# A change to a kernel

A Trainium2 kernel in raw Bass. Each change is traced through the code before it is run; then its result is given, and at the end why.

## The inputs

The reference program's inputs, by name, type and shape:

~~~text
x: float32 [16, 64, 512]
ctx_4096: float32 [16, 64, 512]
pos_BxS2: int32 [16, 64]
mask_BxSxS2_ik0: int32 [16, 64, 64]
L0_xattn_Wq: float32 [64, 64]
L0_xattn_bq: float32 [64]
L0_xattn_Wk: float32 [64, 64]
L0_xattn_bk: float32 [64]
L0_xattn_Wv: float32 [64, 64]
L0_xattn_bv: float32 [64]
L0_xattn_Wo: float32 [64, 64]
L0_xattn_bo: float32 [64]
L0_ffn_Wg: float32 [1376, 512]
L0_ffn_Wu: float32 [1376, 512]
L0_ffn_Wd: float32 [512, 1376]
L0_ffn_ag: float32 [1376]
L0_ffn_au: float32 [1376]
L0_ffn_ad: float32 [512]
L1_xattn_Wq: float32 [512, 4096]
L1_xattn_Wk: float32 [512, 1024]
L1_xattn_Wv: float32 [512, 1024]
L1_xattn_Wo: float32 [4096, 512]
L1_ffn_gate_w: float32 [512, 8]
L1_ffn_expert_w: float32 [8, 512, 512]
~~~

## The kernel

This version passes the check below. Parts that the changes do not touch are left out, as marked.

~~~python
from contextlib import ExitStack
import concourse.bass as bass
import numpy as np
from concourse import mybir
F32 = mybir.dt.float32
F32R = mybir.dt.float32r
I32 = mybir.dt.int32
U32 = mybir.dt.uint32
ALU = mybir.AluOpType
ACT = mybir.ActivationFunctionType
AX_X = mybir.AxisListType.X
P = 128
BATCH, SEQ, E = 16, 64, 512
TT = BATCH * SEQ // P
EC = E // P
# ... lines 16 to 25 left out
HEADS, KVH, HD = 32, 8, 128
GRP = HEADS // KVH
QC = GRP * HD
KVC = 2 * HD
# ... lines 30 to 32 left out
CAP = BATCH * SEQ
# ... lines 34 to 38 left out
def shape_constants():
# ... lines 40 to 42 left out
    c[:, C_HM:C_HH] = (p[:, None] % SEQ) // WD == np.arange(WH)
    c[:, C_HH:C_BAND] = (p[:, None] % (SEQ // 2)) // WD == np.arange(WH // 2)
# ... lines 45 to 61 left out
def live(n, total):
    return not isinstance(n, int) or 0 <= n < total
# ... lines 64 to 75 left out
def mm3(nc, out, l_hi, l_lo, r_hi, r_lo, first, last):
    nc.tensor.matmul(out, l_hi, r_hi, start=first, stop=False)
    nc.tensor.matmul(out, l_hi, r_lo, start=False, stop=False)
    return nc.tensor.matmul(out, l_lo, r_hi, start=False, stop=last)
# ... lines 80 to 84 left out
def allocator(nc, stack):
    def sb(name, shape, dt=F32):
        return stack.enter_context(nc.sbuf_tensor(name, shape, dt))
    def sem(name):
        return stack.enter_context(nc.semaphore(name))
    return sb, sem
def norm_stats(nc, vec, src, tiles, stats, mv, veps, sem_stats, sem_aggr, sem_veps, loaded=None):
# ... lines 92 to 100 left out
    nc.vector.tensor_scalar(veps[:, some], mv[:, some, 1], EPS, None, ALU.add).then_inc(sem_veps, 1)
class NormedRows:
# ... lines 103 to 106 left out
    def __init__(self, nc, sh, st, name, rows):
        sem = allocator(nc, st)[1]
        self.nc, self.sh = nc, sh
        self.stats, self.mv, self.veps, self.std, self.rstd, self.spare = sh.norm_buffers
        self.rows = rows
        (self.counted, self.aggregated, self.eps_added, self.rooted, self.inverted, self.normed, self.transposed,
         self.high_done, self.low_done) = (sem(name + x) for x in
                                           ("_counted", "_aggregated", "_eps_added", "_rooted", "_inverted",
                                            "_normed", "_transposed", "_high", "_low"))
    def give_credits(self, gp):
        self.nc.gpsimd.memset(self.spare[:, 0:1], 0.0).then_inc(self.transposed, 2)
        self.nc.gpsimd.memset(self.spare[:, 1:2], 0.0).then_inc(self.low_done, 1)
    def await_credits(self, vec):
        vec.wait_ge(self.transposed, 2)
        vec.wait_ge(self.low_done, 1)
# ... lines 122 to 127 left out
    def aggregate(self, vec, t, slot):
# ... lines 129 to 131 left out
        self.nc.vector.tensor_scalar(self.veps[:, one], self.mv[:, one, 1], EPS, None, ALU.add).then_inc(self.eps_added, 1)
    def root(self, act, t, slot):
        one = slice(slot, slot + 1)
        act.wait_ge(self.eps_added, t + 1)
        self.nc.scalar.activation(self.std[:, one], self.veps[:, one], ACT.Sqrt).then_inc(self.rooted, 1)
    def normalise(self, vec, t, slot):
# ... lines 138 to 141 left out
        self.nc.vector.tensor_scalar(self.row(t, slot).unsqueeze(1), self.sh.X[:, bass.ds(t, 1), :], self.mv[:, one, 0],
                                     self.rstd[:, one], ALU.subtract, ALU.mult).then_inc(self.normed, 1)
    def row(self, t, slot):
        return self.rows[t if len(self.rows) == TT else slot]
    def transpose(self, pe, t, slot, bank):
        pe.wait_ge(self.normed, t + 1)
        for c in range(EC):
            last = self.nc.tensor.transpose(bank[:, c * P:(c + 1) * P], self.row(t, slot)[:, c * P:(c + 1) * P],
                                            self.sh.const[:, C_ID:C_HM])
        last.then_inc(self.transposed, 1)
    def high(self, act, t, bank):
        act.wait_ge(self.transposed, t + 3)
        self.nc.scalar.activation(self.sh.NTh[:, :, bass.ds(t * P, P)], bank.rearrange("p (c n) -> p c n", c=EC),
                                  ACT.Copy).then_inc(self.high_done, 1)
    def low(self, vec, t, bank):
        vec.wait_ge(self.high_done, t + 1)
        tok = bass.ds(t * P, P)
        self.nc.vector.tensor_tensor(self.sh.NTl[:, :, tok], bank.rearrange("p (c n) -> p c n", c=EC),
                                     self.sh.NTh[:, :, tok].bitcast(F32), ALU.subtract).then_inc(self.low_done, 1)
    def several_by_vector(self, vec, tiles, banks):
        first, end = tiles[0], tiles[-1] + 1
        for t in range(first, end + 2):
# ... lines 164 to 170 left out
            if t >= first + 2:
                self.low(vec, t - 2, banks[t % 2])
# ... lines 173 to 180 left out
    def several_by_tensor(self, pe, tiles, banks):
        for t in tiles:
            if t >= 2:
                pe.wait_ge(self.low_done, t)
            self.transpose(pe, t, t % 2, banks[t % 2])
def window_attention(nc, sh, d, norm, ffn):
    UNITS = TT * UNITS_PER_TILE
    STEPS = (-4, UNITS + 6, 8, UNITS_PER_TILE)
    HH = WH // 2
    FIRST = 2
    with ExitStack() as st:
# ... lines 192 to 198 left out
        wrow = sb("wa_wrow", [SEQ, 4, SEQ])
        brow = sb("wa_brow", [4, SEQ])
# ... lines 201 to 212 left out
        wo = sb("wa_wo", [P, HH, P])
        blank = sb("wa_blank", [P, E])
        exact_id, exact_band = sb("wa_exact_id", [P, P], F32R), sb("wa_exact_band", [P, BLK], F32R)
        SC = sh.PS[:, 0:2, 0:256]
        OH = sh.PS[:, 2:6, 0:2 * HH * BLK]
        CT = [sh.PS[:, 0, :], sh.PS[:, 1, :]]
        VT = sh.PS[:, 6, 0:256]
        AO = sh.PS[:, 6, 256:256 + UNIT_T]
        PJ = sh.PS[:, 7, :]
# ... lines 222 to 229 left out
        S = {x: sem("wa_" + x) for x in names}
        with nc.Block() as block:
# ... lines 232 to 253 left out
            def _(pe):
# ... lines 255 to 259 left out
                for b2 in range(2):
                    half = slice(b2 * SEQ, (b2 + 1) * SEQ)
                    for i in range(4):
                        nc.tensor.matmul(PJ[half, i * SEQ:(i + 1) * SEQ], wrow[:, i, :], ident[:SEQ, :SEQ], start=True, stop=True)
                    last = nc.tensor.matmul(PJ[half, 4 * SEQ:4 * SEQ + 4], brow[:], ident[:4, :4], start=True, stop=True)
# ... lines 265 to 271 left out
                def step(n, u, t):
                    q = u % 4
                    if live(t + 1, TT):
                        if q == 0:
                            if not isinstance(t, int) or t >= 0:
                                pe.wait_ge(S["v_ready"], t + 1)
                            if not isinstance(t, int) or t >= 2:
                                pe.wait_ge(norm.low_done, t - 1)
# ... lines 280 to 288 left out
                    if q == 3 and live(t - 2, TT - 1):
                        if live(t + 1, TT):
                            pe.wait_ge(S["v_ready"], t + 2)
                        else:
                            pe.wait_ge(norm.low_done, t - 1)
# ... lines 294 to 313 left out
                    if live(n, UNITS):
                        for b2 in range(2):
                            nc.tensor.matmul(SC[:, b2, :], exact_id[:], exact_band[:].unsqueeze(1).broadcast_to([P, 256 // BLK, BLK]),
                                             start=True, stop=False)
                        for g in range(2):
                            for i in range(4):
                                for b2 in range(2):
                                    rows = slice(b2 * SEQ, (b2 + 1) * SEQ)
                                    blk = 8 * q + 2 * i + g
                                    last = nc.tensor.matmul(
                                        SC[i * KEYS:(i + 1) * KEYS, b2, g * P:(g + 1) * P],
# ... lines 325 to 335 left out
                    if live(m, UNITS):
# ... lines 337 to 342 left out
                        for h in range(HH):
                            last = nc.tensor.matmul(AO, wo[:, h, :], oh[:, (u - 5) % 2, h, :], start=h == 0, stop=h == HH - 1)
                        last.then_inc(S["ao_mm"], 1)
                    m = n - 4
                    if live(m, UNITS):
                        for g in range(2):
                            for quarter in range(4):
                                for i in range(4):
                                    rows = slice(i * KEYS, (i + 1) * KEYS)
                                    chan = slice(quarter * 32, (quarter + 1) * 32)
                                    b2, half = quarter // 2, quarter % 2
                                    out = OH[chan, i, :].rearrange("p (h g t) -> p h g t", h=HH, g=2)[:, :, g, :]
                                    last = nc.tensor.matmul(out, vt[rows, u % 2, g, chan],
                                                            pt[rows, u % 2, b2, g, half * HH * BLK:(half + 1) * HH * BLK],
# ... lines 357 to 368 left out
            def _(vec):
# ... lines 370 to 379 left out
                for b2 in range(2):
                    half = slice(b2 * SEQ, (b2 + 1) * SEQ)
                    nc.vector.tensor_copy(wT[half, :, half], PJ[half, 0:4 * SEQ].rearrange("p (i c) -> p i c", i=4))
                nc.vector.tensor_copy(bias[:], PJ[:, 4 * SEQ:4 * SEQ + 4]).then_inc(S["w_ready"], 1)
                vec.wait_ge(S["w_ready"], 1)
                for h in range(HH):
                    last = nc.vector.tensor_scalar(wo[:, h, :], wT[:, 3, :], hh4[:, h:h + 1], None, ALU.mult)
                last.then_inc(S["wo_ready"], 1)
                def normalise(t, slot):
# ... lines 389 to 391 left out
                    nc.vector.tensor_scalar(xn[:, slot:slot + 1, :], sh.X[:, one, :], mv[:, one, 0], rstd[:, one],
                                            ALU.subtract, ALU.mult).then_inc(S["normed"], 1)
                normalise(0, 0)
                def step(n, u, t):
# ... lines 396 to 431 left out
                    if live(m, UNITS):
# ... lines 433 to 435 left out
                        nc.vector.scalar_tensor_tensor(x, AO.rearrange("p (a e) -> p a e", a=1), bias[:, 3:4], x,
                                                       ALU.add, ALU.add).then_inc(S["x_added"], 1)
                    if q == 3 and live(t - 2, TT - 1):
                        norm.low(vec, t - 2, PJ)
                    for c in context_due(n):
                        vec.wait_ge(S["ct_hi"], c + 1)
                        tok = slice(c * P, (c + 1) * P)
                        nc.vector.tensor_tensor(sh.CTl[:, :, tok], CT[c % 2].rearrange("p (c n) -> p c n", c=EC),
                                                sh.CTh[:, :, tok].bitcast(F32), ALU.subtract).then_inc(S["ct_lo"], 1)
                unrolled(vec, step, *STEPS)
            @block.gpsimd
            def _(gp):
# ... lines 448 to 457 left out
                def step(n, u, t):
                    m, w = n - 1, (u - 1) % 4
                    if live(m, UNITS):
                        gp.wait_ge(S["maxed"], m + 1)
                        s = sm[:, w, :, :]
                        nc.gpsimd.tensor_tensor(s, s, mx[:, w, :].unsqueeze(2).broadcast_to([P, 16, KEYS]),
                                                ALU.subtract).then_inc(S["subbed"], 1)
# ... lines 465 to 472 left out
            def _(act):
# ... lines 474 to 484 left out
                def step(n, u, t):
# ... lines 486 to 499 left out
                    if q == 1 and live(t - 2, TT - 1):
                        norm.root(act, t - 2, slot)
# ... lines 502 to 522 left out
                    if q == 3 and live(t - 2, TT - 1):
                        norm.high(act, t - 2, PJ)
# ... lines 525 to 568 left out
def gated_ffn(nc, sh, d, norm, ffn, next_norm, cross, spent):
    HALF = TT * P // 2
    STEPS = (0, 4, 10, IT + 2, 2, 2)
    with ExitStack() as st:
# ... lines 573 to 584 left out
        T = [sh.PS[:, 0, :], sh.PS[:, 1, :]]
        G, U = sh.PS[:, 2, :], sh.PS[:, 3, :]
        D = sh.PS[:, 4:8, :]
        names = ("columns d_scaled g_tr u_tr d_tr g_hi u_hi d_hi g_split u_split d_split "
                 "g_mm u_mm silu gated h_hi h_split d_mm added cleared").split()
        S = {x: sem("ff_" + x) for x in names}
        with nc.Block() as block:
# ... lines 592 to 613 left out
            def _(pe):
# ... lines 615 to 622 left out
                def inner(out, wT, slot, half, w):
                    tok = slice(half * HALF, (half + 1) * HALF)
                    for c in range(EC):
                        cols = slice(c * P, c * P + w)
                        last = mm3(nc, out[:w, :], wT[0][:, slot, cols], wT[1][:, slot, cols],
                                   sh.NTh[:, c, tok], sh.NTl[:, c, tok], c == 0, c == EC - 1)
                    return last
                def down(i, slot, tiles, w):
                    for t in tiles:
                        if not isinstance(i, int) or 8 * i + t >= 4:
                            pe.wait_ge(S["added"], 8 * i + (t - 3))
                        tok = slice(t * P, (t + 1) * P)
                        mm3(nc, D[:, t % 4, :], hh[:w, slot, tok], hl[:w, slot, tok],
                            dT[0][:w, slot, :], dT[1][:w, slot, :], True, True).then_inc(S["d_mm"], 1)
                def step(s, u, j):
# ... lines 638 to 673 left out
                    if live(i, IT):
# ... lines 675 to 677 left out
                        if isinstance(i, int) and i == 0:
                            pe.wait_ge(norm.low_done, TT + 1)
# ... lines 680 to 689 left out
            def _(act):
                def high(bank, wT, slot, w, tr, done, free):
                    act.wait_ge(*tr)
                    if free:
                        act.wait_ge(*free)
                    src, dst = bank.rearrange("p (c n) -> p c n", c=EC), wT[0][:, slot, :].rearrange("p (c n) -> p c n", c=EC)
                    nc.scalar.activation(dst[:, :, :w], src[:, :, :w], ACT.Copy).then_inc(S[done], 1)
# ... lines 697 to 708 left out
                norm.root(act, TT - 1, (TT - 1) % 2)
                def step(s, u, j):
                    i = s - 1
                    past = not isinstance(s, int)
                    if isinstance(i, int) and i == 0:
                        norm.high(act, TT - 1, D[:, 3, :])
# ... lines 715 to 721 left out
                    if live(s, IT):
                        high(T[0], gT, u, width(s), (S["g_tr"], s + 1), "g_hi",
# ... lines 724 to 727 left out
                    if live(s, IT):
                        high(T[1], uT, u, width(s), (S["u_tr"], s + 1), "u_hi",
# ... lines 730 to 740 left out
            def _(vec):
# ... lines 742 to 746 left out
                def low(bank, wT, slot, w, hi, done):
                    vec.wait_ge(*hi)
                    src = bank.rearrange("p (c n) -> p c n", c=EC)[:, :, :w]
                    hi_part, dst = (x[:, slot, :].rearrange("p (c n) -> p c n", c=EC)[:, :, :w] for x in wT)
                    nc.vector.tensor_tensor(dst, src, hi_part.bitcast(F32), ALU.subtract).then_inc(S[done], 1)
# ... lines 752 to 758 left out
                def add_down(o, tiles):
                    for t in tiles:
                        vec.wait_ge(S["d_mm"], 8 * o + t + 1)
                        nc.vector.tensor_tensor(sh.X[:, t, :], sh.X[:, t, :], D[:, t % 4, :], ALU.add).then_inc(S["added"], 1)
                def step(s, u, j):
                    i, o = s - 1, s - 2
                    past = not isinstance(s, int)
                    if isinstance(i, int) and i == 0:
                        norm.low(vec, TT - 1, D[:, 3, :])
                    if isinstance(s, int) and s == 3:
                        cross.make_cap(vec)
                    if live(s, IT):
                        low(T[0], gT, u, width(s), (S["g_hi"], s + 1), "g_split")
                    if live(o, IT):
                        add_down(o, (0, 1))
                    if live(s, IT):
                        low(T[1], uT, u, width(s), (S["u_hi"], s + 1), "u_split")
# ... lines 776 to 794 left out
            def _(gp):
                gp.sem_clear(spent)
                next_norm.give_credits(gp)
                gp.wait_ge(ffn.scales, 80)
                def h_low(i, slot, half, w):
                    gp.wait_ge(S["h_hi"], 2 * i + half + 1)
                    tok = slice(half * HALF, (half + 1) * HALF)
                    nc.gpsimd.tensor_tensor(hl[:w, slot, tok], hf[:w, half, :], hh[:w, slot, tok].bitcast(F32),
                                            ALU.subtract).then_inc(S["h_split"], 1)
                def step(s, u, j):
# ... lines 805 to 814 left out
                    if live(s - 1, IT):
# ... lines 816 to 818 left out
                        nc.gpsimd.tensor_tensor(dT[1][:w, 1 - u, :], dad[:w, :], dT[0][:w, 1 - u, :].bitcast(F32),
                                                ALU.subtract).then_inc(S["d_split"], 1)
# ... lines 821 to 823 left out
class CrossInputs:
    SPLITS = {10: (0, 1), 11: (2,), 12: (3,)}
    def __init__(self, nc, sh, st, d):
        sb, sem = allocator(nc, st)
        self.nc, self.sh, self.d = nc, sh, d
# ... lines 829 to 831 left out
        self.wo = [sh.W[:, 2:4, part] for part in range(2)]
# ... lines 833 to 852 left out
    def first_loads(self, sp):
# ... lines 854 to 856 left out
        for h2 in range(2):
            sp.dma_start(self.mask[h2 * SEQ:(h2 + 1) * SEQ, :].rearrange("p (b k) -> p b k", k=SEQ),
# ... lines 859 to 867 left out
    def make_cap(self, vec):
# ... lines 869 to 872 left out
        self.nc.vector.tensor_scalar(flat, flat, MASKED, None, ALU.add).then_inc(self.masked, 1)
# ... lines 874 to 890 left out
    def first_low(self, gp, p):
        gp.wait_ge(self.w_hi, p + 1)
        self.nc.gpsimd.tensor_tensor(self.wq[1][:, 0, p, :], self.raw[:, p % 2, :], self.wq[0][:, 0, p, :].bitcast(F32),
                                     ALU.subtract).then_inc(self.w_split, 1)
# ... lines 895 to 897 left out
    def gate_low(self, gp):
        gp.wait_ge(self.gate_hi, 1)
        self.nc.gpsimd.tensor_tensor(self.gw[1][:], self.graw[:], self.gw[0][:].bitcast(F32), ALU.subtract)
def cross_attention(nc, sh, d, norm, next_norm, cross):
    UNITS = KVH * TT
    AHEAD = 8
    PAIR = 2 * P
    STEPS = (-EC, 8, UNITS - AHEAD, UNITS, 16, TT)
    with ExitStack() as st:
        sb, sem = allocator(nc, st)
        ident = sh.const[:, C_ID:C_HM]
        raw, kvraw, wq, cap, cosT, sinT = cross.raw, cross.kvraw, cross.wq, cross.cap, cross.cosT, cross.sinT
        wo = cross.wo
        wkv = [sb(f"ca_wkv{part}", [P, 2, EC, KVC], F32R) for part in ("h", "l")]
        xc, xs, V, sm, kT, pT, K = views(sh.room, 3 * PAIR, 3 * PAIR, 4 * HD, 2 * 4 * SEQ, 2 * PAIR, 2 * P, HD)
        V = V.rearrange("p (a c) -> p a c", a=4)
        sm = sm.rearrange("p (a x k) -> p a x k", a=2, x=4)
        kT = kT.rearrange("p (a k) -> p a k", a=2)
        qT = sh.qT[:].rearrange("p (a h b x) -> p a h b x", a=2, h=2, b=4)
        mx, su, rc = (sb("ca_" + x, [P, 2, 4]) for x in ("mx", "su", "rc"))
        aT = [sb(f"ca_aT{part}", [P, GRP, P], F32R) for part in ("h", "l")]
        QT = sh.PS[:, 0, :]
        KT = sh.PS[:, 1, 0:PAIR]
        KV = sh.PS[:, 2, 0:KVC]
        PP = sh.PS[:, 3, 0:2 * P]
        SC = sh.PS[:, 4, 0:4 * SEQ]
        AV = sh.PS[:, 5:7, 0:2 * P]
        O = sh.PS[:, 7, :]
        names = ("kv_hi kv_split kv_mm kv_copied qk_mm rope_read roped "
                 "sc_mm capped maxed subbed exped summed recip probs pp_mm pp_copied av_mm av_hi av_lo o_mm added").split()
# ... lines 928 to 938 stand in the diff
            return u // 8 % 2
        with nc.Block() as block:
            @block.sync
            def _(sp):
                def load(chunk_loader, g, p, before):
                    sp.wait_ge(S["w_split"], 8 * g + (before - 1))
                    chunk_loader(sp, g, p)
                load(cross.load_o, 0, 2, 6)
                load(cross.load_o, 0, 3, 7)
                with sp.Fori(1, KVH) as g:
                    for p in range(EC):
                        load(cross.load_q, g, p, p)
                        if p == 1:
                            cross.load_kv(sp, g)
                    for p in range(EC):
                        load(cross.load_o, g, p, EC + p)
                for p in range(EC):
                    sp.wait_ge(S["w_split"], 8 * KVH - 1 + p)
                    sp.dma_start(raw[:, p % 2, :], d["experts"][0, p * P:(p + 1) * P, :]).then_inc(cross.raw_loaded[p % 2], 16)
            def split_source(n, u, g):
                w = (u + AHEAD) % 16
                p, par = w % 8, w // 8
                if p < EC:
                    return [(raw[:, p % 2, :], [x[:, par, p, :] for x in wq],
                             (cross.raw_loaded[p % 2], 64 * g + 16 * (p // 2 + 1)))]
                p -= EC
                return [(kvraw[:, p, :], [x[:, par, p, :] for x in wkv], (cross.kv_loaded, 32 * g + 32)),
                        (raw[:, p % 2, :], [x[:, par, p, :] for x in wo],
                         (cross.raw_loaded[p % 2], 64 * g + 32 + 16 * (p // 2 + 1)))]
            @block.tensor
            def _(pe):
                def step(n, u, g):
                    past = not isinstance(n, int)
                    t, j = u % TT, u % 2
                    if live(n, UNITS):
                        par = gp_of(u)
# ... lines 975 to 979 left out
                        for c in range(EC):
                            last = mm3(nc, KV, sh.CTh[:, c, tok], sh.CTl[:, c, tok],
                                       wkv[0][:, par, c, :], wkv[1][:, par, c, :], c == 0, c == EC - 1)
# ... lines 983 to 985 left out
                        if not past and j == 0 and n < TT:
                            pe.wait_ge(norm.low_done, n + 3)
                        if past or n >= 1:
                            pe.wait_ge(S["rope_read"], n)
                        for member in range(2):
                            head = slice((2 * j + member) * HD, (2 * j + member + 1) * HD)
                            for c in range(EC):
                                mm3(nc, QT[:, member * PAIR:(member + 1) * PAIR], wq[0][:, par, c, head], wq[1][:, par, c, head],
# ... lines 994 to 999 left out
                    scores(n, u, g)
                    turn_probs(n, u, g)
                    project(n, u, g)
                    attend(n, u, g)
                def scores(n, u, g):
                    past, j = not isinstance(n, int), u % 2
                    m = n - 2
                    if live(m, UNITS):
                        slot = (u - 2) // 2 % 2
                        pe.wait_ge(S["roped"], n - j)
                        if past or m >= 1:
                            pe.wait_ge(S["capped"], m)
                        for hp in range(2):
                            for b2 in range(2):
                                c0, b = 2 * hp + b2, 2 * j + b2
                                last = nc.tensor.matmul(SC[:, c0 * SEQ:(c0 + 1) * SEQ], qT[:, slot, hp, b, :],
                                                        kT[:, slot, b * SEQ:(b + 1) * SEQ], start=True, stop=True)
                        last.then_inc(S["sc_mm"], 1)
                def turn_probs(n, u, g):
                    past = not isinstance(n, int)
                    m = n - 3
                    if live(m, UNITS):
                        pe.wait_ge(S["probs"], m + 1)
                        if past or m >= 1:
                            pe.wait_ge(S["pp_copied"], m)
                        for hp in range(2):
                            last = nc.tensor.transpose(PP[:, hp * P:(hp + 1) * P],
                                                       sm[:, (u - 3) % 2, 2 * hp:2 * hp + 2, :].rearrange("p b k -> p (b k)"), ident)
                        last.then_inc(S["pp_mm"], 1)
                def project(n, u, g):
                    past, t = not isinstance(n, int), u % TT
                    m = n - 4
                    if live(m, UNITS):
# ... lines 1033 to 1043 stand in the diff
                    past = not isinstance(n, int)
                    m = n - 3
                    if live(m, UNITS):
                        pe.wait_ge(S["pp_copied"], m + 1)
                        if past or m >= 1:
                            pe.wait_ge(S["av_lo"], m)
                        for b2 in range(2):
                            rows = slice(b2 * SEQ, (b2 + 1) * SEQ)
                            last = nc.tensor.matmul(AV[:, b2, :], V[rows, (u - 3) % 4, :], pT[rows, :], start=True, stop=True)
# ... lines 1053 to 1079 stand in the diff
                def high(part):
                    src, dst, loaded = part
                    act.wait_ge(*loaded)
                    return nc.scalar.activation(dst[0], src, ACT.Copy)
                def first_wo_high(chunks):
                    for p in chunks:
                        high(split_source(p - EC, p - EC + 2 * TT, 0)[1]).then_inc(S["w_hi"], 1)
                def step(n, u, g):
                    past = not isinstance(n, int)
                    rows, tiles, banks = rows_due(n)
                    for t in tiles:
                        rows.root(act, t, t % 2)
                    exponential(n, u, g)
                    if not past and n == UNITS - 1:
                        for t in (0, 1):
                            next_norm.root(act, t, t)
                    attended(n, u, g)
                    if live(n, UNITS):
                        act.wait_ge(S["kv_mm"], n + 1)
                        if past or n >= 1:
                            act.wait_ge(S["qk_mm"], n)
                        if past or n >= 4:
                            act.wait_ge(S["av_mm"], n - 3)
                        nc.scalar.activation(K, KV[:, 0:HD], ACT.Copy)
                        nc.scalar.activation(V[:, u % 4, :], KV[:, HD:], ACT.Copy).then_inc(S["kv_copied"], 1)
                    turned(n, u, g)
                    for t in tiles:
                        rows.high(act, t, banks[t % 2])
                    if not past and n == 0:
                        first_wo_high(range(2, EC))
                    if live(n + AHEAD, UNITS + EC):
                        if u % 8 == 0 and (past or n >= 8):
                            act.wait_ge(S["qk_mm"], 8 * g)
                        if u % 8 == 4 and (past or n >= 8):
                            act.wait_ge(S["o_mm"], 8 * g)
                        *kv, q_or_o = split_source(n, u, g + 1)
                        if kv:
                            high(kv[0]).then_inc(S["kv_hi"], 1)
                        high(q_or_o).then_inc(S["w_hi"], 1)
                def exponential(n, u, g):
                    m = n - 3
                    if live(m, UNITS):
                        act.wait_ge(S["subbed"], m + 1)
                        s = sm[:, (u - 3) % 2, :, :]
                        nc.scalar.activation(s, s, ACT.Exp).then_inc(S["exped"], 1)
                def attended(n, u, g):
                    m = n - 4
# ... lines 1127 to 1133 stand in the diff
                    past = not isinstance(n, int)
                    m = n - 3
                    if live(m, UNITS):
                        act.wait_ge(S["pp_mm"], m + 1)
                        if past or m >= 1:
                            act.wait_ge(S["av_mm"], m)
# ... lines 1140 to 1146 stand in the diff
                        high(split_source(p - EC, p - EC + 2 * TT, 0)[0]).then_inc(S["kv_hi"], 1)
                for t in FIRST:
                    norm.high(act, t, rows_due(0)[2][t % 2])
                first_wo_high(range(2))
                pipeline(act, step, 0, *STEPS[1:])
# ... lines 1152 to 1170 stand in the diff
                norm.await_credits(vec)
                norm.several_by_vector(vec, FIRST, rows_due(0)[2])
                vec.wait_ge(cross.masked, 2)
                vec.wait_ge(cross.table_copied, 4)
                def step(n, u, g):
                    past = not isinstance(n, int)
                    rows, tiles, banks = rows_due(n)
                    if tiles:
                        rows.pair_by_vector(vec, tiles)
                    total(n, u, g)
                    attended_low(n, u, g)
                    add(n, u, g)
                    rotate_all(n, u, g)
                    cap_and_max(n, u, g)
                    for tile in tiles:
                        rows.low(vec, tile, banks[tile % 2])
                    if not past and n == UNITS - 2:
                        next_norm.await_credits(vec)
                        next_stats((0, 1))
                    if not past and n == UNITS - 1:
                        vec.wait_ge(S["kv_split"], EC * KVH)
                        next_normal((0, 1))
                def next_stats(tiles):
                    vec.wait_ge(S["added"], UNITS - TT + tiles[-1] + 1)
                    for t in tiles:
                        next_norm.count(vec, t, t % 2)
                    for t in tiles:
                        next_norm.await_count(vec, t)
                        next_norm.aggregate(vec, t, t % 2)
                def next_normal(tiles):
                    for t in tiles:
# ... lines 1202 to 1208 stand in the diff
                        vec.wait_ge(S["exped"], m + 1)
                        nc.vector.reduce_sum(su[:, w, :], sm[:, w, :, :], AX_X).then_inc(S["summed"], 1)
                        vec.wait_ge(S["summed"], m + 1)
                        nc.vector.reciprocal(rc[:, w, :], su[:, w, :]).then_inc(S["recip"], 1)
                def attended_low(n, u, g):
                    m = n - 4
                    if live(m, UNITS):
# ... lines 1216 to 1223 stand in the diff
                    m = n - 5
# ... lines 1225 to 1231 stand in the diff
                        vec.wait_ge(S["qk_mm"], n + 1)
                        if past or n >= 1:
                            vec.wait_ge(S["roped"], n)
                        pair = slice((t - j) * P, (t - j + 2) * P)
                        for x, count, first in ((QT, 2, 0), (KT, 1, 2 * PAIR)) if j else ((QT, 2, 0),):
                            some = slice(first, first + count * PAIR)
                            def rotate(out, out_rows, table, rows):
                                return nc.vector.tensor_tensor(
                                    out[out_rows, some].rearrange("p (m k) -> p m k", m=count),
                                    x[rows, :].rearrange("p (m k) -> p m k", m=count),
                                    table[rows, pair].unsqueeze(1).broadcast_to([rows.stop - rows.start, count, PAIR]), ALU.mult)
                            rotate(xc, slice(0, P), cosT, slice(0, P))
                            rotate(xs, slice(0, HD // 2), sinT, slice(HD // 2, HD))
                            last = rotate(xs, slice(HD // 2, HD), sinT, slice(0, HD // 2))
                        last.then_inc(S["rope_read"], 1)
                def cap_and_max(n, u, g):
                    past, t = not isinstance(n, int), u % TT
                    m, w = n - 2, u % 2
                    if live(m, UNITS):
                        vec.wait_ge(S["sc_mm"], m + 1)
                        if past or m >= 2:
                            vec.wait_ge(S["pp_mm"], m - 1)
                        s = sm[:, w, :, :]
                        nc.vector.scalar_tensor_tensor(
                            s.rearrange("p (h b) k -> p h (b k)", h=2), SC.rearrange("p (h k) -> p h k", h=2), HD ** -0.5,
                            cap[:, (t - 2) % TT, :].unsqueeze(1).broadcast_to([P, 2, P]),
                            ALU.mult, ALU.min).then_inc(S["capped"], 1)
                        vec.wait_ge(S["capped"], m + 1)
                        nc.vector.reduce_max(mx[:, w, :], s, AX_X).then_inc(S["maxed"], 1)
                pipeline(vec, step, *STEPS)
                at(attended_low, UNITS)
# ... lines 1263 to 1284 stand in the diff
                next_norm.give_credits(gp)
                def low(part):
                    src, dst, loaded = part
                    return nc.gpsimd.tensor_tensor(dst[1], src, dst[0].bitcast(F32), ALU.subtract)
                def weights_low(n, u, g):
                    if live(n + AHEAD, UNITS + EC):
                        *kv, q_or_o = split_source(n, u, g + 1)
                        if kv:
                            gp.wait_ge(S["kv_hi"], EC * g + (u % EC + EC + 1))
                            low(kv[0]).then_inc(S["kv_split"], 1)
                        gp.wait_ge(S["w_hi"], n + (AHEAD + 1))
                        low(q_or_o).then_inc(S["w_split"], 1)
                def first_wo_low(chunks):
                    for p in chunks:
                        gp.wait_ge(S["w_hi"], EC + p + 1)
                        low(split_source(p - EC, p - EC + 2 * TT, 0)[1]).then_inc(S["w_split"], 1)
                def step(n, u, g):
                    past = not isinstance(n, int)
                    j = u % 2
                    scale(n, u, g)
                    if past or n != 0:
                        weights_low(n, u, g)
                    if live(n, UNITS):
                        slot = u // 2 % 2
                        gp.wait_ge(S["rope_read"], n + 1)
                        if past or n - j > 2:
# ... lines 1311 to 1314 left out
                        last = nc.gpsimd.tensor_tensor(qT[:, slot, j, :, :].rearrange("p b (m q) -> p m b q", m=2),
                                                       *parts, ALU.add)
                        if j == 1:
                            last = nc.gpsimd.tensor_tensor(kT[:, slot, :], xc[:, 2 * PAIR:], xs[:, 2 * PAIR:], ALU.add)
# ... lines 1319 to 1323 left out
                def scale(n, u, g):
                    m, w = n - 3, (u - 3) % 2
                    if live(m, UNITS):
                        gp.wait_ge(S["recip"], m + 1)
                        s = sm[:, w, :, :]
                        nc.gpsimd.tensor_tensor(s, s, rc[:, w, :].unsqueeze(2).broadcast_to([P, 4, SEQ]),
                                                ALU.mult).then_inc(S["probs"], 1)
                def shift(n, u, g):
                    m, w = n - 2, u % 2
                    if live(m, UNITS):
                        gp.wait_ge(S["maxed"], m + 1)
                        s = sm[:, w, :, :]
                        nc.gpsimd.tensor_tensor(s, s, mx[:, w, :].unsqueeze(2).broadcast_to([P, 4, SEQ]),
                                                ALU.subtract).then_inc(S["subbed"], 1)
                for p in range(EC):
                    gp.wait_ge(S["kv_hi"], p + 1)
                    low(split_source(p - EC, p - EC + 2 * TT, 0)[0]).then_inc(S["kv_split"], 1)
# ... lines 1341 to 1347 left out
def routed_ffn(nc, sh, d, norm, cross):
# ... lines 1349 to 1353 left out
    with ExitStack() as st:
# ... lines 1355 to 1366 left out
        at = sb("rf_at", [P, TT, EXPERTS], U32)
# ... lines 1368 to 1390 left out
        before = sb("rf_before", [P, SLOT_TILES, EXPERTS - 1])
# ... lines 1392 to 1397 left out
        T = [sh.PS[:, 0, :], sh.PS[:, 1, :]]
        lgT = xr[0:EXPERTS, 0:2, :]
        LGT = [[(sh.PS[0:EXPERTS, 2, :], 0, 0), (sh.PS[0:EXPERTS, 3, 0:PAIR], 1, 0)], [(sh.PS[0:EXPERTS, 7, 0:PAIR], 1, PAIR)]]
        LG, RK = ([sh.PS[:, first + step, 0:TT * EXPERTS].rearrange("p (t e) -> p t e", e=EXPERTS) for step in (0, 2)]
                  for first in (4, 3))
        TOTAL = sh.PS[:, 6, 0:EXPERTS]
        D = sh.PS[:, 4:8, :]
# ... lines 1405 to 1411 left out
        S = {x: sem("rf_" + x) for x in names}
        with nc.Block() as block:
# ... lines 1414 to 1433 left out
            def _(pe):
                def logits(late):
                    for out, half, start in LGT[late]:
                        tok = slice(half * 4 * P + start, half * 4 * P + start + out.shape[-1])
                        for c in range(EC):
                            last = mm3(nc, out, gw[0][:, c, :], gw[1][:, c, :], sh.NTh[:, c, tok], sh.NTl[:, c, tok],
# ... lines 1440 to 1462 left out
                pe.wait_ge(norm.low_done, TT + 1)
# ... lines 1464 to 1480 left out
                for j in range(SLOT_TILES):
# ... lines 1482 to 1490 left out
                    for c in range(EC):
                        hi, lo = (W[:, bass.ds(at_ring, 1), part, c, :].rearrange("p a n -> p (a n)") for part in range(2))
                        last = mm3(nc, D[:, j % 4, :], sh.NTh[:, c, place_of], sh.NTl[:, c, place_of], hi, lo,
# ... lines 1494 to 1496 left out
            def _(act):
# ... lines 1498 to 1519 left out
                for t in LATE:
                    norm.root(act, t, t % 2)
                logits_out(0)
                for t in LATE:
                    norm.high(act, t, T[t % 2])
# ... lines 1525 to 1545 left out
            def _(gp):
                def expert_low(e):
                    for p in range(EC):
                        k = e * EC + p
                        gp.wait_ge(S["w_hi"], k - EC + 1)
                        nc.gpsimd.tensor_tensor(W[:, place(e), 1, p, :], raw[:, k % RAW, :], W[:, place(e), 0, p, :].bitcast(F32),
                                                ALU.subtract).then_inc(S["w_split"], 1)
# ... lines 1553 to 1587 left out
            def _(vec):
                def choose(tiles, counted, found):
# ... lines 1590 to 1606 left out
                    nc.vector.tensor_tensor(both[:, some, :], pick[:, some, 0, :], pick[:, some, 1, :], ALU.add
                                            ).then_inc(S["merged"], n)
                def give_slots(tiles, counted, turn):
# ... lines 1610 to 1612 left out
                    nc.vector.tensor_tensor(rank[:, some, :], RK[tiles is LATE][:, some, :], base.unsqueeze(1).broadcast_to([P, n, EXPERTS]),
                                            ALU.add).then_inc(S["chain"], 1)
# ... lines 1615 to 1623 left out
                for t in LATE:
                    norm.low(vec, t, T[t % 2])
# ... lines 1626 to 1632 left out
                nc.vector.tensor_tensor(e2[:], top[:, :, 1], top[:, :, 0], ALU.subtract).then_inc(S["weighed"], 1)
# ... lines 1634 to 1648 left out
                nc.vector.tensor_scalar(free_f[:], ends[:], 1.0, None, ALU.add).then_inc(S["chain"], 1)
# ... lines 1650 to 1657 left out
                nc.vector.tensor_scalar(plan_f[:, 1, :], expert[:], float(EC), float(EC), ALU.mult, ALU.add).then_inc(S["chain"], 1)
                vec.wait_ge(S["chain"], 24)
                nc.vector.tensor_tensor(plan_f[:, 0, :], expert[:], in_ring[:], ALU.add).then_inc(S["chain"], 1)
                nc.vector.tensor_tensor(row[:], tile_no, ahead[:], ALU.subtract).then_inc(S["chain"], 1)
# ... lines 1662 to 1664 left out
                nc.vector.scalar_tensor_tensor(plan_f[:, 2, :], expert[:], float(CAP), row[:], ALU.mult, ALU.add
# ... lines 1666 to 1671 left out
                def compact_slots():
# ... lines 1673 to 1677 left out
                    nc.vector.tensor_tensor(ends[:], ends[:], tiles_of[:], ALU.subtract).then_inc(S["chain"], 1)
                    vec.wait_ge(S["chain"], 32)
                    nc.vector.tensor_scalar(stores_f[:], stores_f[:], 16.0, None, ALU.mult).then_inc(S["chain"], 1)
                    nc.vector.scalar_tensor_tensor(ends[:], ends[:], float(P), base, ALU.mult, ALU.subtract).then_inc(S["chain"], 1)
                    vec.wait_ge(S["chain"], 34)
                    nc.vector.tensor_copy(stores[:], stores_f[:]).then_inc(S["chain"], 1)
                    nc.vector.tensor_tensor(rank[:], rank[:], wide(ends[:], TT), ALU.add).then_inc(S["chain"], 1)
# ... lines 1685 to 1696 left out
                def weigh():
                    vec.wait_ge(S["weighed"], 2)
                    nc.vector.tensor_scalar(s2[:], e2[:], 1.0, None, ALU.add).then_inc(S["chain"], 1)
# ... lines 1700 to 1710 left out
                    nc.vector.tensor_tensor(use_wt[:], part_wt[:, 0], part_wt[:, 1], ALU.add).then_inc(S["chain"], 1)
                for j in range(SLOT_TILES):
                    vec.wait_ge(S["x_hi"], j + 1)
                    tok = slice(j % TT * P, (j % TT + 1) * P)
                    nc.vector.tensor_tensor(sh.NTl[:, :, tok], T[j % 2].rearrange("p (c n) -> p c n", c=EC),
                                            sh.NTh[:, :, tok].bitcast(F32), ALU.subtract).then_inc(S["x_lo"], 1)
# ... lines 1717 to 1721 left out
                for k in range(2):
                    for t in range(TT):
# ... lines 1724 to 1728 left out
                        nc.vector.scalar_tensor_tensor(x, held[n % HELD], use_wt[:, k, t:t + 1], x, ALU.mult, ALU.add
                                                       ).then_inc(S["combined"], 1)
def two_layers_kernel(nc, d):
    with ExitStack() as st:
        sh = Shared()
        sh.X = st.enter_context(nc.sbuf_tensor("X", [P, TT, E], F32))
        sh.const = st.enter_context(nc.sbuf_tensor("const", [P, C_BASE], F32))
        sh.PS = st.enter_context(nc.psum_tensor("PS", [P, 8, 512], F32))
        sh.NTh, sh.NTl, sh.CTh, sh.CTl = (
            st.enter_context(nc.sbuf_tensor(x, [P, EC, TT * P], F32R)) for x in ("NTh", "NTl", "CTh", "CTl"))
# ... lines 1739 to 1741 left out
        sh.norm_buffers = NormedRows.buffers(allocator(nc, st)[0])
        sh.qT = st.enter_context(nc.sbuf_tensor("qT", [P, 4 * E], F32))
        norm1, norm2 = (NormedRows(nc, sh, st, name, views(sh.qT, E, E, E, E)[2:]) for name in ("n1", "n2"))
        sh.room = st.enter_context(nc.sbuf_tensor("room", [P, GatedInputs.SIZE], F32))
# ... lines 1746 to 1748 left out
        sh.W = st.enter_context(nc.sbuf_tensor("W", [P, RING, 2, EC, E], F32R))
# ... lines 1750 to 1763 left out
def kernel(**inputs):
# ... lines 1765 to 1774 left out
    d["out"] = nc.dram_tensor("out", (BATCH, SEQ, E), F32, kind="ExternalOutput").ap()
# ... lines 1776 to 1778 left out
~~~

## The check

Each version is built for the chip and then run in the instruction-level simulator with its race detector on. The run must end, and the outputs must be finite and agree with the reference within bounds. A version can fail by a data race, a semaphore race, a deadlock, NaN or inf, wrong values, a read of memory that it has not written, or a refusal by the build. The simulator fills memory that was never written with NaN and refuses most reads of bytes that still belong to an earlier tile.

## Change 1, to the kernel above

~~~diff
--- before.py
+++ after.py
@@ -928,11 +928,16 @@
         S = {x: sem("ca_" + x) for x in names}
         S["w_hi"], S["w_split"] = cross.w_hi, cross.w_split
         FIRST = range(2)
-        NB = [sh.PS[:, x, :] for x in range(3)]
+        NB = [sh.PS[:, x, :] for x in range(2)]
         def rows_due(n):
             if isinstance(n, int) and n in range(3):
                 return norm, (2 * n + 2, 2 * n + 3), [sh.PS[:, 5, :], sh.PS[:, 6, :]]
             return None, (), None
+        def out_bank(m):
+            return sh.PS[:, 2, :] if isinstance(m, int) and m > UNITS - EC and m % 2 else O
+        spare_aT = [x[:, 0, 0:2, :].rearrange("p c n -> p (c n)").rearrange("p (h q) -> p h q", h=GRP) for x in wkv]
+        def aT_of(m):
+            return spare_aT if isinstance(m, int) and m == UNITS - 2 else aT
         def at(step, n):
             return step(n, n % 16, n // TT)
         def gp_of(u):
@@ -1033,11 +1038,11 @@
                         par = gp_of(u - 4)
                         pe.wait_ge(S["av_lo"], m + 1)
                         if past or m >= 1:
-                            pe.wait_ge(S["added"], m)
+                            pe.wait_ge(S["added"], m if past or m <= UNITS - EC else m - 1)
                         if t == 4:
                             pe.wait_ge(S["w_split"], 8 * g + 8)
                         for h in range(GRP):
-                            last = mm3(nc, O, aT[0][:, h, :], aT[1][:, h, :], wo[0][:, par, h, :], wo[1][:, par, h, :],
+                            last = mm3(nc, out_bank(m), aT_of(m)[0][:, h, :], aT_of(m)[1][:, h, :], wo[0][:, par, h, :], wo[1][:, par, h, :],
                                        h == 0, h == GRP - 1)
                         last.then_inc(S["o_mm"], 1)
                 def attend(n, u, g):
@@ -1053,27 +1058,27 @@
                         last.then_inc(S["av_mm"], 1)
                 def next_rows(tiles):
                     for t in tiles:
-                        if t >= 3:
-                            pe.wait_ge(next_norm.low_done, t - 1)
-                        next_norm.transpose(pe, t, t % 2, NB[t % 3])
+                        if t >= 2:
+                            pe.wait_ge(next_norm.low_done, t)
+                        next_norm.transpose(pe, t, t % 2, NB[t % 2])
                 norm.several_by_tensor(pe, FIRST, rows_due(0)[2])
                 pipeline(pe, step, *STEPS)
                 pe.wait_ge(S["rope_read"], UNITS)
                 pe.wait_ge(S["kv_copied"], UNITS)
                 next_rows((0, 1))
+                at(scores, UNITS)
                 at(project, UNITS)
-                at(scores, UNITS)
                 at(turn_probs, UNITS)
+                at(scores, UNITS + 1)
                 at(attend, UNITS)
-                at(scores, UNITS + 1)
-                at(project, UNITS + 1)
                 at(turn_probs, UNITS + 1)
                 at(attend, UNITS + 1)
+                at(project, UNITS + 1)
                 at(turn_probs, UNITS + 2)
+                at(attend, UNITS + 2)
                 at(project, UNITS + 2)
-                at(attend, UNITS + 2)
+                at(project, UNITS + 3)
                 next_rows((2, 3))
-                at(project, UNITS + 3)
                 next_rows((4, 5))
             @block.scalar
             def _(act):
@@ -1127,7 +1132,7 @@
                     if live(m, UNITS):
                         act.wait_ge(S["av_mm"], m + 1)
                         for b2 in range(2):
-                            last = nc.scalar.activation(aT[0][:, :, b2 * SEQ:(b2 + 1) * SEQ],
+                            last = nc.scalar.activation(aT_of(m)[0][:, :, b2 * SEQ:(b2 + 1) * SEQ],
                                                         AV[:, b2, :].rearrange("p (h q) -> p h q", h=GRP), ACT.Copy)
                         last.then_inc(S["av_hi"], 1)
                 def turned(n, u, g):
@@ -1140,7 +1145,7 @@
                         nc.scalar.activation(pT, PP, ACT.Copy).then_inc(S["pp_copied"], 1)
                 def next_high(tiles):
                     for t in tiles:
-                        next_norm.high(act, t, NB[t % 3])
+                        next_norm.high(act, t, NB[t % 2])
                 for t in FIRST:
                     norm.root(act, t, t % 2)
                     for p in (2 * t, 2 * t + 1):
@@ -1152,19 +1157,17 @@
                 at(attended, UNITS)
                 at(exponential, UNITS)
                 next_high((0, 1))
+                at(exponential, UNITS + 1)
                 at(turned, UNITS)
                 at(attended, UNITS + 1)
-                at(exponential, UNITS + 1)
                 at(turned, UNITS + 1)
                 at(exponential, UNITS + 2)
                 at(attended, UNITS + 2)
                 at(turned, UNITS + 2)
-                for t in (2, 3):
+                at(attended, UNITS + 3)
+                for t in (2, 3, 4, 5):
                     next_norm.root(act, t, t % 2)
-                at(attended, UNITS + 3)
                 next_high((2, 3))
-                for t in (4, 5):
-                    next_norm.root(act, t, t % 2)
                 next_high((4, 5))
             @block.vector
             def _(vec):
@@ -1202,7 +1205,7 @@
                         next_norm.normalise(vec, t, t % 2)
                 def next_low(tiles):
                     for t in tiles:
-                        next_norm.low(vec, t, NB[t % 3])
+                        next_norm.low(vec, t, NB[t % 2])
                 def total(n, u, g):
                     m, w = n - 3, (u - 3) % 2
                     if live(m, UNITS):
@@ -1216,8 +1219,8 @@
                         vec.wait_ge(S["av_hi"], m + 1)
                         for b2 in range(2):
                             q = slice(b2 * SEQ, (b2 + 1) * SEQ)
-                            last = nc.vector.tensor_tensor(aT[1][:, :, q], AV[:, b2, :].rearrange("p (h q) -> p h q", h=GRP),
-                                                           aT[0][:, :, q].bitcast(F32), ALU.subtract)
+                            last = nc.vector.tensor_tensor(aT_of(m)[1][:, :, q], AV[:, b2, :].rearrange("p (h q) -> p h q", h=GRP),
+                                                           aT_of(m)[0][:, :, q].bitcast(F32), ALU.subtract)
                         last.then_inc(S["av_lo"], 1)
                 def add(n, u, g):
                     t = u % TT
@@ -1225,7 +1228,7 @@
                     if live(m, UNITS):
                         vec.wait_ge(S["o_mm"], m + 1)
                         x = sh.X[:, (t - 5) % TT, :]
-                        nc.vector.tensor_tensor(x, x, O, ALU.add).then_inc(S["added"], 1)
+                        nc.vector.tensor_tensor(x, x, out_bank(m), ALU.add).then_inc(S["added"], 1)
                 def rotate_all(n, u, g):
                     past, t, j = not isinstance(n, int), u % TT, u % 2
                     if live(n, UNITS):
@@ -1263,22 +1266,22 @@
                 at(add, UNITS)
                 at(total, UNITS)
                 at(cap_and_max, UNITS)
-                next_stats((2, 3))
-                next_low((0, 1))
+                at(add, UNITS + 1)
+                at(total, UNITS + 1)
                 at(cap_and_max, UNITS + 1)
-                at(total, UNITS + 1)
                 at(attended_low, UNITS + 1)
-                at(add, UNITS + 1)
                 at(total, UNITS + 2)
                 at(attended_low, UNITS + 2)
+                next_low((0, 1))
+                at(add, UNITS + 2)
+                next_stats((2, 3))
+                at(attended_low, UNITS + 3)
                 next_normal((2, 3))
-                at(add, UNITS + 2)
                 next_stats((4, 5))
-                at(attended_low, UNITS + 3)
+                at(add, UNITS + 3)
+                next_normal((4, 5))
+                at(add, UNITS + 4)
                 next_low((2, 3))
-                next_normal((4, 5))
-                at(add, UNITS + 3)
-                at(add, UNITS + 4)
                 next_low((4, 5))
             @block.gpsimd
             def _(gp):
~~~

### Trace

**1. Hunks in order.**
- Definitions: `NB` shrinks from banks 0-2 to 0-1. New `out_bank(m)` (bank 2 for odd m above 60, else `O`, bank 7), `spare_aT` over `wkv[part][:, 0, 0:2, :]`, and `aT_of(m)` (spare at m = 62).
- `project`: the `added` wait becomes m-1 for m > 60; output bank and aT are now functions of m.
- PE tail: `next_rows` waits `low_done >= t` from t = 2; projects and scores are reordered.
- Scalar: `attended` writes `aT_of(m)`; `next_high` uses `t % 2`; `exponential(65)` moves up and roots 2-5 are grouped after `attended(67)`.
- Vector: `next_low`, `attended_low` and `add` follow the new banks and buffers; tail reordered.

**2. Shapes and names.** UNITS = 8·8 = 64, EC = 4. `wkv` is [128, 2, 4, 256] F32R. `[:, 0, 0:2, :]` is 2·256 = 512 contiguous elements, split 4 × 128, the shape of `aT[part]` [P, 4, 128], same dtype. Dim 0 is untouched. There is no new allocation. `isinstance` guards keep dynamic m on `aT` and `O`. Legal.

**3. Is par 0 of `wkv` free at m = 62?** The last group, g = 7, has par = 1. Group 6 reads par 0 until n = 55. Could the look-ahead write it again? `live(n + AHEAD, UNITS + EC)` allows n up to 59. For n = 56..59, u = 8..11, so w = 0..3 and p < EC: only `wq` is written. The kv parts need p >= EC, n = 60 and up, which is not live. The last par 0 kv writes come at n = 44..47. Scalar wrote part 0; Pool, behind its `kv_hi` wait, wrote part 1, and Vector has passed `vec.wait_ge(S["kv_split"], EC * KVH)`. PE's reads precede `attend(65)`, whose `av_mm` 63 gates the new write. MATMULs complete in program order, as the Trainium skill's TensorE page says, so that increment covers them. The bytes are free.

**4. aT overwrites.** In steady state `project` of m is issued before `attend` of m+1, so `av_mm` protects aT. New PE tail, as m:
- S62, P60, T61, S63, A61, T62, A62, P61, T63, A63, P62, P63.
- `attended` 61 waits av_mm 62 (A61, after P60): safe on aT.
- `attended` 62 waits av_mm 63 (A62), issued before P61. On aT this would collide with P61's read, but m = 62 goes to the spare.
- `attended` 63 waits av_mm 64 (A63), after P61, and writes aT; P62 reads the spare. Safe.
- The low halves wait `av_hi`, hence the same order. P62 waits av_lo 63 and P63 waits av_lo 64, so all reads follow writes.

**5. Output banks.** P60 to O waits added 60 (m = 59 consumed). P61 to bank 2 waits added 60. Who last read bank 2? KV, and PE waited `kv_copied` 64. P62 to O needs m = 60 consumed: the wait is added 61. P63 to bank 2 needs m = 61 consumed: added 62. Vector's `add` uses `out_bank` with the same m. Does the removed third NB matter? Norm tiles now stay in banks 0 and 1, so none meets bank 2. Each `mm3` group starts with h == 0, c-free `start=True`, and no other group is open in that bank.

**6. Norm banks.** Tiles 0 and 1 go to banks 0 and 1 after `rope_read` 64. `low_done` has one credit, so after low(k) it is k+2. Tile 2 waits 2: low(0) done. Tile 3 waits 3: low(1). Tile 4 waits 4: low(2). Tile 5 waits 5: low(3). Low follows high by `high_done`, so both readers of the bank are done.

**7. Deadlock walk, attention part.** Vector tail: AL60, add59, total61, cap62, add60, total62, cap63, AL61, total63, AL62, low(0,1), add61, stats(2,3), AL63.
- cap62: sc_mm 63 from S62 and pp_mm 61 from before. add60: o_mm 61 from P60 (av_lo 61, added 60), both already issued by Vector.
- total62: exped 63, by Scalar after high(0,1), which needs only transposes 0 and 1. Its subbed 63 needs cap62.
- cap63: sc_mm 64 from S63, which follows T61 (probs 62 from total61) and capped 63. pp_mm 62 is T61.
- A61: pp_copied 62 from `turned(64)`. T62: probs 63 from total62. A62: pp_copied 63, av_lo 62 from AL61, which is reached after cap63.
- P61: av_lo 62. T63: probs 64, from total63, exped 64, subbed 64, cap63. `exponential(66)` follows `turned(65)`, whose pp_mm 63 is T62.
- A63: av_lo 63 from AL62, pp_copied 64; Scalar's `attended(66)` needs av_mm 63, given. P63: AL63 follows add61, whose o_mm 62 is P61.
The Pool tail is left out; either order of its scales and shifts that alternates with units serves these demands.

**8. Walk, norm part.** stats(2,3) waits added 60, met. normal(2,3) needs roots 2 and 3, which Scalar reaches after `attended(67)`, needing only A63. Roots 4 and 5 wait eps 5 and 6 from stats(4,5), which wait added 62, met by add61. Then add62 (o_mm 63), normal(4,5), add63, low(2,3), low(4,5). Does normal(4,5) wait on something later? The row wait is left out; reuse of a slot asks for transposes 2 and 3, which need low(0), low(1) and normed 3, 4: all earlier in Vector. High(2,3) follows roots 4 and 5, which do not need normal(4,5). Transpose 4 wants low(2), which needs high(2) from transpose 2. No cycle.

**9. Grouped roots on two slots.** Could root(4) overwrite std slot 0 before it is inverted? It waits for aggregate(4), issued after normalise(2), which uses the finished inverse. veps slot 0 is rewritten only after root(2) was waited for. Held.

**10. Reordered small buffers.** total62 rewrites rc[0]; scale 60 finished, since cap62 waited pp_mm 61. total63 rewrites rc[1]; cap63 waited pp_mm 62. mx[1] for 63: total61's exped 62 implies shift 61 read it. sm slot 1 for 63: pp_mm 62. pT: `turned` keeps `av_mm >= m`. X tile 5 is counted only after added 62.

**11. Weighing.** No wait lacks its producer and no overwrite lacks an order. The riskiest new access is Scalar's m = 62 write beside P61; `aT_of` redirects it, and its bytes are idle as step 3 shows. Remaining doubt lies in the unseen Pool tail and norm waits. A pass is forecast.

Verdict before the run: it passes the check (chance of passing: 88 in 100).

### Result

The version passed the check. It also gave the right result on a Trainium2 chip.

## Why change 1 passed

A near version failed with a data race:

~~~text
RaceCondition: Single-core race (core 0)
WRITE(ca_aTh) without proper synchronization with prior op READ(ca_aTh) which is PE instruction #6487, but this WRITE is only synchronized with PE instructions through #6485.
Prior Instruction I-7625 :  PE Matmult out=[dt.float32@PS_set+1024:[[4096, 128], [1, 512]]] in=[dt.float32r@W_set+14336:[[16384, 128], [1, 512]], dt.float32r@ca_aTh_set:[[512, 128], [1, 128]]] start_tensor_calc=False stop_tensor_calc=False tile_size=(128, 128) tile_position=(0, 0) 
[cut]
~~~

From that version to this one:

~~~diff
--- before.py
+++ after.py
@@ -936,4 +936,7 @@
         def out_bank(m):
             return sh.PS[:, 2, :] if isinstance(m, int) and m > UNITS - EC and m % 2 else O
+        spare_aT = [x[:, 0, 0:2, :].rearrange("p c n -> p (c n)").rearrange("p (h q) -> p h q", h=GRP) for x in wkv]
+        def aT_of(m):
+            return spare_aT if isinstance(m, int) and m == UNITS - 2 else aT
         def at(step, n):
             return step(n, n % 16, n // TT)
@@ -1040,5 +1043,5 @@
                             pe.wait_ge(S["w_split"], 8 * g + 8)
                         for h in range(GRP):
-                            last = mm3(nc, out_bank(m), aT[0][:, h, :], aT[1][:, h, :], wo[0][:, par, h, :], wo[1][:, par, h, :],
+                            last = mm3(nc, out_bank(m), aT_of(m)[0][:, h, :], aT_of(m)[1][:, h, :], wo[0][:, par, h, :], wo[1][:, par, h, :],
                                        h == 0, h == GRP - 1)
                         last.then_inc(S["o_mm"], 1)
@@ -1130,5 +1133,5 @@
                         act.wait_ge(S["av_mm"], m + 1)
                         for b2 in range(2):
-                            last = nc.scalar.activation(aT[0][:, :, b2 * SEQ:(b2 + 1) * SEQ],
+                            last = nc.scalar.activation(aT_of(m)[0][:, :, b2 * SEQ:(b2 + 1) * SEQ],
                                                         AV[:, b2, :].rearrange("p (h q) -> p h q", h=GRP), ACT.Copy)
                         last.then_inc(S["av_hi"], 1)
@@ -1217,6 +1220,6 @@
                         for b2 in range(2):
                             q = slice(b2 * SEQ, (b2 + 1) * SEQ)
-                            last = nc.vector.tensor_tensor(aT[1][:, :, q], AV[:, b2, :].rearrange("p (h q) -> p h q", h=GRP),
-                                                           aT[0][:, :, q].bitcast(F32), ALU.subtract)
+                            last = nc.vector.tensor_tensor(aT_of(m)[1][:, :, q], AV[:, b2, :].rearrange("p (h q) -> p h q", h=GRP),
+                                                           aT_of(m)[0][:, :, q].bitcast(F32), ALU.subtract)
                         last.then_inc(S["av_lo"], 1)
                 def add(n, u, g):
~~~

The weakest place is Scalar's write of the high attention part for m = 62. `attended` waits `act.wait_ge(S["av_mm"], m + 1)`, that is 63, met by `at(attend, UNITS + 1)`. The new PE order issues `at(project, UNITS + 1)`, m = 61, after it, so that wait does not cover the projection's reads of `aT`. What keeps it right is `return spare_aT if isinstance(m, int) and m == UNITS - 2 else aT`; m = 63 returns to `aT`, but its wait for av_mm 64 covers projection 61.

The near version lacked this line. Its message names a write to `ca_aTh` ordered through PE #6485 against a read by #6487. The output `PS_set+1024` is bank 2, hence odd m. `W_set+14336` is 3·4096 + 2048: ring slot 3, low part, h = 0, the second matmul of an `mm3`. So #6485 is likely the last matmul of attend 62, and #6487 the second of projection 61; the message does not print the writer, likely `attended` for m = 62.

The spare bytes, par 0 of `wkv`, are idle: group 7 uses par 1, and Vector's `vec.wait_ge(S["kv_split"], EC * KVH)` precedes the low pass that releases attend 62, which also orders Pool's earlier reads. The deciding rule, that a wait covers only PE work up to its increment, comes from the code and the message.

The trace in hindsight. Step 4 decided it: it placed attend 62 before projection 61, saw the collision on `aT` and closed it with the spare. Step 3 covers PE's reads and Pool's writes of `wkv` but does not list Pool's reads of the high part; the `kv_split` wait it quotes closes them too. Step 7 left the Pool tail open, and steps 8 and 9 leaned on left-out norm waits; the pass and the correct chip result settle those doubts for this version.

To carry over. When a pipeline's tail is reordered so that a consumer is issued after the instruction whose semaphore releases the next write of its buffer, list for each unit which reads that semaphore still covers. Where it no longer does, check that the write also waits for those reads, or that it goes to other bytes and every earlier reader and writer of those is ordered before it.
